# A change to a kernel

A Trainium2 kernel in raw Bass. Each change is traced through the code before it is run; then its result is given, and at the end why.

## The inputs

The reference program's inputs, by name, type and shape:

~~~text
x: float32 [6250, 256]
src: int32 [100000]
dst: int32 [100000]
edge_attr_64: float32 [100000, 64]
edge_type_6: int32 [100000]
edge_weight: float32 [100000]
node_type_3: int32 [6250]
L0_gnn_ln_g: float32 [256]
L0_gnn_ln_b: float32 [256]
L0_gnn_Wq: float32 [256, 256]
L0_gnn_bq: float32 [256]
L0_gnn_Wk: float32 [256, 256]
L0_gnn_bk: float32 [256]
L0_gnn_Wv: float32 [256, 256]
L0_gnn_bv: float32 [256]
L0_gnn_Wo: float32 [256, 256]
L0_gnn_bo: float32 [256]
L0_gnn_Wdk: float32 [256, 64]
L0_gnn_bdk: float32 [256]
L0_gnn_Wdv: float32 [256, 64]
L0_gnn_bdv: float32 [256]
L1_gnn_Wk: float32 [3, 256, 256]
L1_gnn_bk: float32 [3, 256]
L1_gnn_Wq: float32 [3, 256, 256]
L1_gnn_bq: float32 [3, 256]
L1_gnn_Wv: float32 [3, 256, 256]
L1_gnn_bv: float32 [3, 256]
L1_gnn_Wa: float32 [3, 256, 256]
L1_gnn_ba: float32 [3, 256]
L1_gnn_rel_pri: float32 [6, 4]
L1_gnn_rel_att: float32 [6, 4, 64, 64]
L1_gnn_rel_msg: float32 [6, 4, 64, 64]
L1_gnn_skip: float32 [3]
L1_gnn_ln_g: float32 [3, 256]
L1_gnn_ln_b: float32 [3, 256]
~~~

## The kernel

This version passes the check below. Parts that the changes do not touch are left out, as marked.

~~~python
from contextlib import ExitStack
import numpy as np
import concourse.bass as bass
from concourse import mybir
F32 = mybir.dt.float32
F32R = mybir.dt.float32r
BF16 = mybir.dt.bfloat16
I32 = mybir.dt.int32
ALU = mybir.AluOpType
ACT = mybir.ActivationFunctionType
AX = mybir.AxisListType.X
ds = bass.ds
P = 128
N, E, D, R = 6250, 100000, 256, 64
TYPES, RELS, HEADS = 3, 6, 4
DK = D // HEADS
HALF = D // P
EPS = 1e-5
CUTOFF = 5.0
SUB = 21
SEG = SUB * RELS
PER_GROUP = 6
GROUP = SUB * PER_GROUP
GROUPS = -(-N // GROUP)
SUBS = GROUPS * PER_GROUP
NP = GROUPS * GROUP
MINI = 16
MINIS = E // MINI
PER_PART = 800
EP = P * PER_PART
REAL_PARTS = E // PER_PART
T0, T1 = 4, 3
CH0, CH1 = T0 * P, T1 * P
U = 8
# ... lines 35 to 37 left out
PARTS = 3
Q_ROW = PARTS * D + 2
SUB_ROWS, SUB_COLS = 100, 3
# ... lines 41 to 44 left out
    def slot(self, depth):
        return self.off % depth
# ... lines 47 to 57 left out
def wait(eng, sem, item, lag=0, per=1, extra=0):
    value = item.count(lag, per, extra)
    if not (isinstance(value, int) and value <= 0):
        eng.wait_ge(sem, value)
def hold(eng, held, sem, value):
    eng.wait_ge(sem, value)
    eng.sem_inc(held, 1)
def wait_slot(eng, sems, item, dmas=1):
    eng.wait_ge(sems[item.slot(item.unroll)], item.round() * (16 * dmas))
# ... lines 67 to 85 left out
def run_chunks(eng, steps, stages):
    most = max(lag for lag, _ in stages)
    for s in range(2 * U):
        for lag, f in stages:
            if s >= lag:
                f(Item(s // U, s % U - lag, U))
    with eng.Fori(2, steps) as i:
        for u in range(U):
            for lag, f in stages:
                f(Item(i, u - lag, U))
    for e in range(most):
        for lag, f in stages:
            if e < lag:
                f(Item(steps, e - lag, U))
def halves(ap):
    return ap.rearrange("(c p) n -> p c n", p=P)
def build(nc, x, rec, edge_feat_t, node_type, w0, out):
    with ExitStack() as top:
        def sem(name):
            return nc.alloc_semaphore(name=name)
        def sems(name, n):
            return [sem(f"{name}{k}") for k in range(n)]
        def keep(name, shape, dt=F32):
            return top.enter_context(nc.sbuf_tensor(name, shape, dt))
        def dram(name, shape, dt=F32):
# ... lines 111 to 118 stand in the diff
        agg_d = dram("agg0_table", [(GROUPS + 1) * GROUP, D])
        x1_d, h1_d = dram("x1", [NP, D]), dram("h1", [NP, D])
        kv1_d = dram("kv1_table", [NP, 2 * D])
        qrel_d = dram("q_by_relation", [NP * RELS, D])
        acc_d = dram("acc1_table", [(SUBS + 1) * SEG, HEADS * (DK + 1)])
        ident = keep("ident", [P, P])
# ... lines 125 to 130 left out
        before = nc.snapshot_sems()
# ... lines 132 to 136 left out
        c.update(w1=w1, w1_loaded=w1_loaded)
        edges_0(nc, c)
        nc.clear_and_free_semaphores(nc.allocated_since(before))
        nc.all_engine_barrier()
        nodes_1(nc, c)
        edges_1(nc, c)
        nodes_out(nc, c)
# ... lines 144 to 149 stand in the diff
        rec_in = sb("rec_in", [P, PER_PART, 4], I32)
        rec_out = sb("rec_out", [P, PER_PART, 4])
        key = sb("key", [P, PER_PART])
# ... lines 153 to 207 stand in the diff
                def link(ins):
                    ins.then_inc(link_sem, 1)
                    links[0] += 1
                    dve.wait_ge(link_sem, links[0])
                dve.memset(half_pi[:], float(np.pi) / 2).then_inc(filled, 1)
# ... lines 213 to 215 left out
                for table, fill in ((c["lo0"], MINIS), (c["lo1"], MINIS), (c["n0"], 1), (c["n1"], 1)):
                    link(dve.memset(table, fill))
                dve.wait_ge(loaded, 16)
# ... lines 219 to 228 stand in the diff
                dve.tensor_copy(rec_out[:, :, 2], key[:])
                dve.wait_ge(cosine_ready, 1)
# ... lines 231 to 252 stand in the diff
                dve.tensor_reduce(lo0_f[:], lo_f.rearrange("o (g j) -> o g j", j=PER_GROUP), AX, ALU.min)
                link(dve.tensor_reduce(hi0_f[:], hi_f[:].rearrange("o (g j) -> o g j", j=PER_GROUP), AX, ALU.max))
                dve.tensor_copy(c["lo0"][:, 0:GROUPS], lo0_f[:])
                link(dve.tensor_tensor(hi0_f[:], hi0_f[:], lo0_f[:], ALU.subtract))
                m0, m1 = CH0 // MINI, CH1 // MINI
                a0, a1 = c["n0"][:, 0:GROUPS], c["n1"][:, 0:SUBS]
                link(dve.tensor_scalar(a0, hi0_f[:], float(m0 - 1), None, ALU.add))
                link(dve.tensor_scalar(a0, a0, m0.bit_length() - 1, None, ALU.arith_shift_right))
# ... lines 261 to 270 left out
def nodes_0(nc, c):
    sem, sems = c["sem"], c["sems"]
    w0 = c["w0"]
    UN = 4
    with ExitStack() as ctx:
        def sb(name, shape, dt=F32):
            return ctx.enter_context(nc.sbuf_tensor(name, shape, dt))
        def ps(name, shape):
            return ctx.enter_context(nc.psum_tensor(name, shape, F32))
# ... lines 280 to 291 left out
        kv = [sb(f"kv0{k}", [GROUP, 2 * D]) for k in range(4)]
# ... lines 293 to 313 left out
        held = sem("node0_held")
        with nc.Block() as block:
            @block.sync
            def _(sp):
# ... lines 318 to 325 left out
                def store_kv(it):
                    k = it.slot(4)
                    wait(sp, kv_ready, it)
                    sp.dma_start(c["kv0_d"][ds(it.index * GROUP, GROUP), :], kv[k][:]).then_inc(kv_stored[k], 16)
# ... lines 330 to 343 left out
            def _(pool):
                pool.wait_ge(w_loaded, 80)
                def residual(it):
                    k = it.slot(4)
                    wait(pool, h_ready, it)
                    if not (isinstance(it.i, int) and it.index < UN):
                        pool.wait_ge(xh_stored[k], it.round(0) * 16)
                    pool.tensor_tensor(xhs[k][:], xs[k][:], hs[k][:], ALU.add).then_inc(xh_sum, 1)
                    wait(pool, xh_sum, it)
                    pool.tensor_tensor(xhs[k][:], xhs[k][:], b_o[0:GROUP, :], ALU.add).then_inc(xh_ready, 1)
                def last_part(it):
                    k = it.slot(4)
                    wait(pool, q_second, it)
                    pool.tensor_tensor(q_parts[k][0:GROUP, 2 * D:3 * D], q_rest[k][:], q_parts[k][0:GROUP, D:2 * D],
                                       ALU.subtract).then_inc(q_last, 1)
                run_stages(pool, GROUPS, ((2, residual), (8, last_part)), UN)
            @block.scalar
            def _(act):
                act.wait_ge(w_loaded, 80)
                def root(a):
                    def f(it):
                        k = it.slot(4)
                        wait(act, mean_ready[a], it)
                        wait(act, shift_ready[a], it, 4)
                        act.activation(std[a][k][:], mv[a][k][:, 1:2], ACT.Sqrt,
                                       bias=c["eps"][0:GROUP, :]).then_inc(std_ready[a], 1)
# ... lines 370 to 403 left out
            def _(dve):
# ... lines 405 to 414 left out
                    def f(it):
                        k = it.slot(4)
                        if a == 0:
                            wait_slot(dve, x_loaded, it)
                        else:
                            wait(dve, h_ready, it)
                        dve.bn_stats(stat[a][k][:], src[k][:]).then_inc(stat_ready[a], 1)
                    return f
                def moments(a):
                    def f(it):
                        k = it.slot(4)
                        wait(dve, stat_ready[a], it)
                        dve.sem_inc(held, 1)
                        wait(dve, shift_ready[a], it, 4)
                        dve.sem_inc(held, 1)
                        dve.bn_aggr(mv[a][k][:], stat[a][k][:]).then_inc(mean_ready[a], 1)
                    return f
                def inverse(a):
                    def f(it):
                        k = it.slot(4)
                        wait(dve, std_ready[a], it)
                        wait(dve, h_ready if a == 0 else xn_ready, it, 4)
                        dve.reciprocal(rstd[a][k][:], std[a][k][:]).then_inc(rstd_ready[a], 1)
                    return f
                def offset(a):
                    def f(it):
                        k = it.slot(4)
                        wait(dve, rstd_ready[a], it)
                        dve.scalar_tensor_tensor(shift[a][k][:], mv[a][k][:, 0:1], -1.0, rstd[a][k][:],
                                                 ALU.mult, ALU.mult).then_inc(shift_ready[a], 1)
# ... lines 445 to 464 left out
            def _(pe):
                pe.wait_ge(w_loaded, 80)
                def turn(it):
                    k = it.slot(4)
                    wait(pe, xn_ready, it)
                    wait(pe, xnT_ready, it, 2, per=HALF)
                    for j in range(HALF):
                        ins = pe.transpose(xnT_p[k % 2][:, j, :], xn[k][:, j * P:(j + 1) * P],
                                           c["ident"][0:GROUP, 0:GROUP])
                    ins.then_inc(xnT_turned, 1)
                def project(it):
                    k = it.slot(4)
                    wait(pe, xnT_ready, it, per=HALF)
                    wait(pe, q_ready, it, 2)
                    wait(pe, kv_ready, it, 2)
                    for j in range(HALF):
                        pe.matmul(q_p[k % 2][:], xnT[k][:, j, :], w_qkv[:, j, 0:D], start=j == 0, stop=j == HALF - 1)
                    for j in range(HALF):
                        ins = pe.matmul(kv_p[k % 2][:], xnT[k][:, j, :], w_qkv[:, j, D:3 * D],
                                        start=j == 0, stop=j == HALF - 1)
                    ins.then_inc(qkv_summed, 1)
                run_stages(pe, GROUPS, ((4, turn), (5, project)), UN)
def edges_0(nc, c):
    sem, sems = c["sem"], c["sems"]
    w0 = c["w0"]
    with ExitStack() as ctx:
        def sb(name, shape, dt=F32):
            return ctx.enter_context(nc.sbuf_tensor(name, shape, dt))
        def ps(name, shape, dt=F32):
            return ctx.enter_context(nc.psum_tensor(name, shape, dt))
        PAIR = T0 // 2
        TILE_ORDER = tuple(h * PAIR + t for t in range(PAIR) for h in range(2))
        BIAS_REST = 32
# ... lines 498 to 502 left out
        rec = [sb(f"rec{k}", [P, T0, 4]) for k in range(U)]
        feat = [sb(f"feat{k}", [P, PAIR, P]) for k in range(U)]
        lead = [sb(f"feat_lead{k}", [P, PAIR, P], F32R) for k in range(2)]
        rest = [sb(f"feat_rest{k}", [P, PAIR, P], F32R) for k in range(2)]
        q_blk = [sb(f"q_blk{k}", [P, Q_ROW], BF16) for k in range(U)]
        keep = [sb(f"keep{k}", [GROUP, 1]) for k in range(U)]
        kv = [sb(f"kv{k}", [P, T0, 2 * D]) for k in range(U)]
# ... lines 510 to 525 left out
        lead_ready, rest_ready = sem("feat_lead_ready"), sem("feat_rest_ready")
        loaded, gathered = sems("edge0_loaded", U), sems("kv0_gathered", U)
        keep_ready, hot_ready, hot_w_ready = sem("keep_ready"), sem("hot_ready"), sem("hot_weighted")
        hotT_turned, hotT_ready = sem("hotT_turned"), sem("hotT_ready")
        gates_summed, gates_ready = sem("gates_summed"), sem("gates_ready")
        qe_ready, qk_ready, attn_ready = sem("qe_ready"), sem("qk_ready"), sem("attn_ready")
        attn_act_ready, weight_ready = sem("attn_act_ready"), sem("weight_ready")
        msg_ready, msg_summed, total_ready = sem("msg_ready"), sem("msg_summed"), sem("total_ready")
        stored, held = sem("total_stored"), sem("edge0_held")
        LOADS = 3
        def first_of(s):
            return q_blk[s][:, PARTS * D:Q_ROW].bitcast(F32)
        with nc.Block() as block:
            @block.sync
            def _(sp):
                sp.wait_ge(filled, 1)
                for h in range(2):
                    sp.dma_start(w_raw[h * R:(h + 1) * R, :], w0["w_edge"]).then_inc(w_loaded, 16)
                    for row in (h * R, h * R + BIAS_REST):
                        sp.dma_start(b_raw[row:row + 1, :], w0["b_edge"]).then_inc(w_loaded, 16)
                steps = chunk_steps(sp, c["steps0"])
                blk, k_in, first, n, at, quad, row, done = (
# ... lines 548 to 551 left out
                def load(it):
# ... lines 553 to 560 left out
                    col = sp.snap(quad, min_val=0, max_val=(EP - CH0) // T0)
# ... lines 562 to 564 left out
                    sp.sem_inc(held, 1)
                    sp.dma_start(rec[k][:], c["rec_d"][ds(edge, CH0), :].rearrange("(p t) f -> p t f", t=T0)
                                 ).then_inc(loaded[k], 16)
                    sp.dma_start(feat[k][:], c["edge_feat_t"][:, :, ds(col, P)]).then_inc(loaded[k], 16)
                    sp.dma_start(q_blk[k][:], c["q0_d"][ds(node * P, P), :]).then_inc(loaded[k], 16)
# ... lines 570 to 582 left out
                def store(it):
# ... lines 584 to 586 left out
                    sp.sem_inc(held, 1)
                    wait(sp, stored, it, 1, per=16)
                    sp.sem_inc(held, 1)
                    sp.dma_start(c["agg_d"][ds(b * GROUP, GROUP), :], total[k][:]).then_inc(stored, 16)
                run_chunks(sp, steps, ((0, load), (5, store)))
                sp.wait_ge(stored, Item(steps, -1, U).count(per=16))
                sp.sem_inc(held, 1)
                sp.wait_ge(c["w1_loaded"], 16 * len(c["w1"]))
# ... lines 595 to 622 stand in the diff
                def split_lead(it):
                    k, s = it.slot(2), it.slot(U)
                    wait_slot(act, loaded, it, LOADS)
                    wait(act, gates_summed, it, 2, per=T0)
                    act.copy(lead[k][:], feat[s][:]).then_inc(lead_ready, 1)
                def hot_out(it):
# ... lines 629 to 632 left out
                def attn_silu(it):
                    k = it.slot(2)
                    wait(act, attn_ready, it)
                    wait(act, weight_ready, it, 2)
                    act.activation(attn_act[k][:], attn[k][:], ACT.Silu).then_inc(attn_act_ready, 1)
                def gates_silu(half):
                    def f(it):
# ... lines 640 to 645 stand in the diff
                            act.activation(gates[k][:, t, :], gates_p[t][:], ACT.Silu).then_inc(gates_ready, 1)
                    return f
                def weigh_hot(it):
                    k = it.slot(2)
                    wait(act, weight_ready, it)
                    wait(act, msg_summed, it, 2)
                    for t in range(T0):
# ... lines 653 to 660 stand in the diff
                dve.memset(ones[:], 1.0).then_inc(filled, 1)
                for k in range(U):
                    dve.memset(total[k][:], 0.0).then_inc(filled, 1)
                dve.wait_ge(filled, U + 2)
                dve.tensor_copy(ones_r[:], ones[:])
                dve.tensor_copy(ident16[:], c["ident"][:])
# ... lines 667 to 671 left out
                dve.tensor_tensor(w_rest[:], w_raw[:], w_lead[:], ALU.subtract).then_inc(w_ready, 1)
                for h in range(2):
                    row = slice(h * R + BIAS_REST, h * R + BIAS_REST + 1)
                    dve.tensor_tensor(b_rows[row, :], b_raw[row, :], b_lead[row, :], ALU.subtract).then_inc(w_ready, 1)
                steps = chunk_steps(dve, c["steps0"])
                def one_hot(it):
                    s = it.slot(U)
                    wait_slot(dve, loaded, it, LOADS)
                    wait(dve, hot_w_ready, it, 4)
                    dve.scalar_tensor_tensor(hot[it.slot(4)][:],
                                             c["iota"][:].rearrange("p (o n) -> p o n", o=1).to_broadcast([P, T0, GROUP]),
                                             first_of(s), rec[s][:, :, 1:2].to_broadcast([P, T0, GROUP]),
                                             ALU.add, ALU.is_equal).then_inc(hot_ready, 1)
                def same_block(it):
# ... lines 686 to 688 left out
                    dve.tensor_tensor(keep[s][:], first_of(s)[0:GROUP], first_of(last)[0:GROUP],
                                      ALU.is_equal).then_inc(keep_ready, 1)
                def q_times_k(it):
                    k, s = it.slot(2), it.slot(U)
# ... lines 693 to 698 stand in the diff
                    dve.sem_inc(held, 1)
                    wait(dve, qk_ready, it)
                    dve.sem_inc(held, 1)
                    for t in range(T0):
                        ins = dve.tensor_tensor_reduce(qk[k][:, t, :], qk[k][:, t, :], gates[k][:, t, 0:D], 1.0, 0.0,
                                                       ALU.mult, ALU.add, attn[k][:, t:t + 1])
                    ins.then_inc(attn_ready, 1)
                def add_total(it):
# ... lines 707 to 709 left out
                    wait(dve, stored, it, U, per=16)
                    wait(dve, total_ready, it, 1)
                    dve.scalar_tensor_tensor(total[s][:], total[it.prev().slot(U)][:], keep[s][:],
                                             sum_p[:, k, :], ALU.mult, ALU.add).then_inc(total_ready, 1)
                def weights(it):
                    k, s = it.slot(2), it.slot(U)
                    wait(dve, attn_act_ready, it)
                    wait(dve, hot_w_ready, it, 2)
                    dve.tensor_tensor(weight[k][:], attn_act[k][:], rec[s][:, :, 3], ALU.mult).then_inc(weight_ready, 1)
                def messages(it):
                    k, s = it.slot(2), it.slot(U)
# ... lines 721 to 728 stand in the diff
                steps = chunk_steps(pe, c["steps0"])
                def turn(it):
                    wait(pe, hot_ready, it)
                    wait(pe, hotT_ready, it, 1)
                    for t in range(T0):
                        ins = pe.transpose(hotT_p[:, t, :], hot[it.slot(4)][:, t, :], ident16[:])
                    ins.then_inc(hotT_turned, 1)
                def edge_gates(it):
                    k = it.slot(2)
                    wait(pe, rest_ready, it)
                    for pair in range(PAIR):
                        for at in (2 * pair, 2 * pair + 1):
                            if not (isinstance(it.i, int) and it.index == 0):
                                pe.wait_ge(gates_ready, it.count(2, T0, at + 1))
# ... lines 743 to 749 left out
                        for t, rows in tiles:
                            pe.matmul(gates_p[t][:], rest[k][rows, pair, :], w_lead[rows, :],
                                      start=False, stop=True).then_inc(gates_summed, 1)
                def q_of_edges(it):
                    k, s = it.slot(2), it.slot(U)
                    wait(pe, hotT_ready, it)
                    wait(pe, qk_ready, it, 1)
# ... lines 757 to 761 left out
                def sum_messages(it):
                    k = it.slot(2)
                    wait(pe, hot_w_ready, it)
                    wait(pe, msg_ready, it)
# ... lines 766 to 771 left out
def nodes_1(nc, c):
    sem, sems = c["sem"], c["sems"]
    w0 = c["w0"]
    UN = 4
    KINDS = TYPES * HALF
    with ExitStack() as ctx:
        def sb(name, shape, dt=F32):
            return ctx.enter_context(nc.sbuf_tensor(name, shape, dt))
        def ps(name, shape):
            return ctx.enter_context(nc.psum_tensor(name, shape, F32))
        w_o, w_raw, a_raw, prior = (c["w1"][name] for name in ("w_o", "w_kvq1", "a_rel", "prior"))
# ... lines 783 to 801 left out
        kv = [sb(f"kv1{k}", [GROUP, 2 * D]) for k in range(4)]
# ... lines 803 to 815 left out
        loaded, bias_got = sems("node1_loaded", UN), sems("b_kvq_gathered", UN)
# ... lines 817 to 825 left out
        held = sem("node1_held")
        LOADS = 4
        with nc.Block() as block:
            @block.sync
            def _(sp):
                def load(it):
# ... lines 832 to 834 left out
                    sp.sem_inc(held, 1)
# ... lines 836 to 869 left out
            def _(pool):
                def gather(it):
                    k = it.slot(4)
                    wait_slot(pool, loaded, it, LOADS)
                    pool.sem_inc(held, 1)
                    wait(pool, q_ready, it, 4)
                    pool.sem_inc(held, 1)
                    pool.indirect_dma_start(bias[k][:], None, w0["b_kvq1"],
                                            bass.IndirectOffsetOnAxis(ap=kind_col[k][:], axis=0)
                                            ).then_inc(bias_got[k], 16)
                run_stages(pool, GROUPS, ((1, gather),), UN)
            @block.scalar
            def _(act):
# ... lines 883 to 922 left out
            def _(dve):
# ... lines 924 to 999 left out
            def _(pe):
# ... lines 1001 to 1021 left out
                def project(it):
# ... lines 1023 to 1026 left out
                    def sum_parts(dst, cols):
                        for a in range(KINDS):
                            lead, rest = (x[k][:, a // HALF, a % HALF, :] for x in (hT_lead, hT_rest))
# ... lines 1030 to 1058 left out
def edges_1(nc, c):
    sem, sems = c["sem"], c["sems"]
    w0 = c["w0"]
    with ExitStack() as ctx:
        def sb(name, shape, dt=F32):
            return ctx.enter_context(nc.sbuf_tensor(name, shape, dt))
        def ps(name, shape, dt=F32):
            return ctx.enter_context(nc.psum_tensor(name, shape, dt))
        spread_head = sb("spread_head", [HEADS * PARTS, HEADS, SEG], BF16)
        identity = sb("ident_bf16", [P, P], BF16)
        rec = [sb(f"rec1{k}", [P, T1, 4]) for k in range(U)]
# ... lines 1070 to 1072 left out
        kv = [sb(f"kv1c{k}", [P, T1, 2 * D]) for k in range(U)]
# ... lines 1074 to 1080 left out
        rest = [[sb(f"score_rest{k}{j}", [P, T1, HEADS]) for j in range(PARTS - 1)] for k in range(2)]
        parts = [sb(f"score_parts{k}", [P, T1, PARTS, HEADS], BF16) for k in range(2)]
        partsT = [sb(f"score_partsT{k}", [PARTS * HEADS, CH1], BF16) for k in range(2)]
        junk = [sb(f"masked_scores{k}", [SEG, HEADS, CH1]) for k in range(2)]
# ... lines 1085 to 1100 left out
        loaded, gathered = sems("edge1_loaded", U), sems("kv1_gathered", U)
        dist_ready, mask_ready, local_ready, hot_ready, hotT_ready = sem("dist1"), sem("mask1"), sem("local1"), sem("hot1"), sem("hotT1")
        qe_ready, qk_ready, score_ready = sem("qe1"), sem("qk1"), sem("score1")
# ... lines 1104 to 1109 left out
        stored, held = sem("acc_stored"), sem("edge1_held")
        LOADS = 4
# ... lines 1112 to 1172 left out
                def gather(it):
                    k = it.slot(U)
                    wait_slot(pool, loaded, it, LOADS)
                    pool.sem_inc(held, 1)
                    wait(pool, wv_ready, it, U)
                    pool.sem_inc(held, 1)
                    for t in range(T1):
                        pool.indirect_dma_start(
                            kv[k][:, t, :], None, c["kv1_d"],
                            bass.IndirectOffsetOnAxis(ap=rec[k][:, t, 0:1].bitcast(I32), axis=0)
                        ).then_inc(gathered[k], 16)
# ... lines 1184 to 1238 left out
                dve.tensor_copy(identity[:], c["ident"][:]).then_inc(filled, 1)
# ... lines 1240 to 1259 left out
                    def f(it):
                        k = it.slot(2)
                        if j == 0:
                            wait(dve, score_ready, it)
                            wait(dve, partsT_turned, it, 2)
                        else:
                            dve.wait_ge(split_ready, it.count(1, 4, 2 * j))
                        src = score[it.slot(4)] if j == 0 else rest[k][j - 1]
                        dve.tensor_copy(parts[k][:, :, j, :], src[:]).then_inc(split_ready, 1)
                    return f
                def rest_part(j):
                    def f(it):
                        k = it.slot(2)
                        dve.wait_ge(split_ready, it.count(1, 4, 2 * j + 1))
                        src = score[it.slot(4)] if j == 0 else rest[k][j - 1]
                        if j == 0:
                            dve.tensor_tensor(rest[k][0][:], src[:], parts[k][:, :, j, :],
                                              ALU.subtract).then_inc(split_ready, 1)
                        else:
                            dve.tensor_tensor(parts[k][:, :, j + 1, :], src[:], parts[k][:, :, j, :],
                                              ALU.subtract).then_inc(split_ready, 1)
                    return f
                def maxima(h):
                    def f(it):
                        k, s = it.slot(2), it.slot(U)
                        if h == 0:
                            wait(dve, spread_ready, it)
                            dve.sem_inc(held, 1)
                            wait(dve, mask_ready, it)
                            dve.sem_inc(held, 1)
                            wait(dve, top_ready, it, 2, per=HEADS)
                            dve.sem_inc(held, 1)
                            wait(dve, peak_ready, it, U)
                            dve.sem_inc(held, 1)
                        dve.tensor_tensor_reduce(junk[k][:, h, :], score_p[:, h, :], mask[it.slot(4)][:], 1.0, -BIG,
                                                 ALU.add, ALU.max, top[s][:, h:h + 1]).then_inc(top_ready, 1)
# ... lines 1296 to 1382 left out
def nodes_out(nc, c):
    sem, sems = c["sem"], c["sems"]
    w0 = c["w0"]
    UN = 8
    with ExitStack() as ctx:
        def sb(name, shape, dt=F32):
            return ctx.enter_context(nc.sbuf_tensor(name, shape, dt))
        def ps(name, shape):
            return ctx.enter_context(nc.psum_tensor(name, shape, F32))
# ... lines 1392 to 1432 left out
        loaded, typed_got = sems("out_loaded", UN), sems("typed_gathered", UN)
# ... lines 1434 to 1443 left out
        stored, held = sems("out_stored", UN), sem("out_held")
        LOADS, WEIGHTS = 5, 4
# ... lines 1446 to 1453 left out
        with nc.Block() as block:
            @block.sync
            def _(sp):
# ... lines 1457 to 1484 left out
            def _(pool):
                def gather(it):
                    k = it.slot(UN)
                    wait_slot(pool, loaded, it, LOADS)
                    pool.sem_inc(held, 1)
                    wait(pool, affine_ready, it, UN)
                    pool.sem_inc(held, 1)
                    pool.indirect_dma_start(typed[k][:], None, w0["typed"],
                                            bass.IndirectOffsetOnAxis(ap=kind_col[k][:], axis=0)
                                            ).then_inc(typed_got[k], 16)
                    wait(pool, res_ready, it, UN)
                    pool.tensor_tensor(xh[k][:], x1[k][:], h1[k][:], ALU.add).then_inc(xh_ready, 1)
# ... lines 1497 to 1517 left out
            def _(act):
# ... lines 1519 to 1542 left out
            def _(dve):
# ... lines 1544 to 1621 left out
                def variance(it):
# ... lines 1623 to 1626 left out
                    dve.sem_inc(held, 1)
# ... lines 1628 to 1633 left out
                def shifts(it):
                    k = it.slot(UN)
                    wait(dve, rstd_ready, it)
                    dve.scalar_tensor_tensor(shift[k][:], mv[k][:, 0:1], -1.0, rstd[k][:],
                                             ALU.mult, ALU.mult).then_inc(shift_ready, 1)
                def finish(it):
# ... lines 1640 to 1644 left out
                    dve.scalar_tensor_tensor(res[k][:], normed[k][:], count[k][:, 1:2], xh[k][:],
                                             ALU.mult, ALU.add).then_inc(res_ready, 1)
# ... lines 1647 to 1650 left out
            def _(pe):
                pe.wait_ge(w_loaded, 16 * WEIGHTS)
                pe.wait_ge(filled, 1)
                def turn(it):
# ... lines 1655 to 1661 left out
                    for pair in range(PAIRS):
                        if pair == 0:
                            wait(pe, meanT_act, it, 1, per=2)
# ... lines 1665 to 1674 left out
                def relate(it):
                    k = it.slot(2)
                    wait(pe, meanT_act, it, per=2)
# ... lines 1678 to 1694 left out
def device_arrays(a):
    def f(name):
        return np.ascontiguousarray(a[name])
# ... lines 1698 to 1701 left out
    rec = np.empty((EP, 4), np.int32)
# ... lines 1703 to 1707 left out
    prior = np.empty((P, HALF, RELS), np.float32)
# ... lines 1709 to 1721 left out
    return {
        "x": padded(f("x"), NP),
        "rec": rec,
        "edge_feat_t": np.ascontiguousarray(
            padded(f("edge_attr_64"), EP).reshape(EP // T0, 2, T0 // 2, R).transpose(1, 3, 2, 0)).reshape(
                2 * R, T0 // 2, EP // T0),
        "node_type": padded(f("node_type_3").astype(np.int32, copy=False), NP)[None, :],
        "w_qkv": np.concatenate([f("L0_gnn_Wq").T, f("L0_gnn_Wk").T, f("L0_gnn_Wv").T], 1),
        "b_qkv": np.concatenate([f("L0_gnn_bq"), f("L0_gnn_bk"), f("L0_gnn_bv")])[None, :],
        "b_o": f("L0_gnn_bo")[None, :],
        "gamma_t": np.ascontiguousarray(f("L0_gnn_ln_g").reshape(HALF, P).T),
        "beta_t": np.ascontiguousarray(f("L0_gnn_ln_b").reshape(HALF, P).T),
        "w_edge": np.concatenate([f("L0_gnn_Wdk").T, f("L0_gnn_Wdv").T], 1),
# ... lines 1735 to 1740 stand in the diff
        "b_kvq1": np.concatenate([f("L1_gnn_bk"), f("L1_gnn_bv"), f("L1_gnn_bq")], 1),
        "a_rel": a_rel,
        "m_rel": m_rel,
        "prior": prior,
        "par1": par1.reshape(2 * P, 3 * SUBS),
        "spread_head": spread_head.reshape(PARTS * HEADS, HEADS, SEG).astype(mybir.dt.np(BF16)),
# ... lines 1747 to 1764 left out
~~~

## The check

Each version is built for the chip and then run in the instruction-level simulator with its race detector on. The run must end, and the outputs must be finite and agree with the reference within bounds. A version can fail by a data race, a semaphore race, a deadlock, NaN or inf, wrong values, a read of memory that it has not written, or a refusal by the build. The simulator fills memory that was never written with NaN and refuses most reads of bytes that still belong to an earlier tile.

## Change 1, to the kernel above

~~~diff
--- before.py
+++ after.py
@@ -111,8 +111,7 @@
             return nc.dram_tensor(name, shape, dt, kind="Internal").ap()
         rec_d = dram("edge_records", [EP, 4])
         key_d = dram("segment_keys", [1, EP])
-        span_d = dram("mini_spans", [2, MINIS])
-        range_d = dram("block_ranges", [2, SUBS])
+        reach_d = dram("mini_reach", [2 * REAL_PARTS, PER_PART // MINI])
         q0_d = dram("q0_table", [GROUPS * P, Q_ROW], BF16)
         kv0_d = dram("kv0_table", [NP, 2 * D])
         xh_d = dram("x_plus_h", [NP, D])
@@ -144,6 +143,7 @@
 def prepare(nc, c):
     sem = c["sem"]
     w0 = c["w0"]
+    ROW = PER_PART // MINI
     with ExitStack() as ctx:
         def sb(name, shape, dt=F32):
             return ctx.enter_context(nc.sbuf_tensor(name, shape, dt))
@@ -153,55 +153,82 @@
         clip = sb("clip", [P, PER_PART])
         cosine = sb("cosine", [P, PER_PART])
         half_pi = sb("half_pi", [P, 1])
-        span = sb("span", [REAL_PARTS, 2, PER_PART // MINI])
-        span_all = sb("span_all", [SUB_ROWS, 2, MINIS])
+        span = sb("span", [REAL_PARTS, 2, ROW])
+        inner = sb("inner", [REAL_PARTS, 2, ROW])
+        order = sb("order", [REAL_PARTS, 2, REAL_PARTS])
+        ends = sb("ends", [P, 2, REAL_PARTS])
+        carry = sb("carry", [REAL_PARTS, 2])
+        junk = sb("junk", [P, 2, REAL_PARTS])
+        reach = sb("reach", [REAL_PARTS, 2, ROW])
+        outer = sb("outer", [P, 2, REAL_PARTS])
         begin = sb("begin", [SUB_ROWS, SUB_COLS])
         end = sb("end", [SUB_ROWS, SUB_COLS])
-        reach = sb("reach", [SUB_ROWS, MINIS])
-        junk = sb("junk", [SUB_ROWS, MINIS])
+        full = sb("full", [SUB_ROWS, 2, SUB_COLS])
+        row_of = sb("row_of", [SUB_ROWS, 2, SUB_COLS], I32)
+        fine = sb("fine", [SUB_ROWS, 2, SUB_COLS, ROW])
+        partial = sb("partial", [SUB_ROWS, 2, SUB_COLS])
         edge_range = sb("edge_range", [SUB_ROWS, 2, SUB_COLS])
         row = sb("row", [1, 2, SUBS])
         lo_f, hi_f, len_f = row[:, 0, :], sb("hi_f", [1, SUBS]), sb("len_f", [1, SUBS])
         lo0_f, hi0_f = sb("lo0_f", [1, GROUPS]), sb("hi0_f", [1, GROUPS])
         total = sb("total", [1, 2])
         total_i = sb("total_i", [1, 2], I32)
+        ends_p = ctx.enter_context(nc.psum_tensor("ends_p", [P, 2, REAL_PARTS], F32))
+        row_p = [ctx.enter_context(nc.psum_tensor(f"row_p{a}", [1, SUBS], F32)) for a in range(2)]
         loaded, consts_loaded = sem("prep_loaded"), sem("prep_consts")
         filled = sem("prep_filled")
         clipped, cosine_ready = sem("prep_clipped"), sem("prep_cosine")
-        span_ready, span_stored, span_back = sem("span_ready"), sem("span_stored"), sem("span_back")
+        inner_ready, ends_spread = sem("inner_ready"), sem("ends_spread")
+        reach_ready, reach_stored = sem("reach_ready"), sem("reach_stored")
+        rows_ready, fine_got = sem("rows_ready"), sem("fine_got")
         rec_ready, stored = sem("rec_ready"), sem("prep_stored")
-        range_ready, range_stored, row_back = sem("range_ready"), sem("range_stored"), sem("row_back")
+        range_ready, range_turned = sem("range_ready"), sem("range_turned")
         link_sem = sem("prep_chain")
         with nc.Block() as block:
             @block.sync
             def _(sp):
                 sp.dma_start(rec_in[:], c["rec"].rearrange("(p t) f -> p t f", p=P)).then_inc(loaded, 16)
+                sp.dma_start(c["ident"][:], w0["ident"]).then_inc(consts_loaded, 16)
+                sp.dma_start(order[:], w0["order"]).then_inc(consts_loaded, 16)
                 sp.dma_start(begin[:], w0["begin"]).then_inc(consts_loaded, 16)
-                sp.dma_start(c["ident"][:], w0["ident"]).then_inc(consts_loaded, 16)
                 sp.dma_start(c["iota"][:], w0["iota"].to_broadcast([P, GROUP])).then_inc(consts_loaded, 16)
-                sp.wait_ge(span_ready, 2)
-                sp.dma_start(c["span_d"].rearrange("a (p m) -> p a m", p=REAL_PARTS),
-                             span[:]).then_inc(span_stored, 16)
-                sp.wait_ge(span_stored, 16)
-                sp.dma_start(span_all[:], c["span_d"].rearrange("a (o n) -> o a n", o=1)
-                             .to_broadcast([SUB_ROWS, 2, MINIS])).then_inc(span_back, 16)
+                sp.wait_ge(reach_ready, 2)
+                sp.dma_start(c["reach_d"].rearrange("(a p) m -> p a m", p=REAL_PARTS),
+                             reach[:]).then_inc(reach_stored, 16)
                 sp.wait_ge(rec_ready, 1)
                 sp.dma_start(c["rec_d"].rearrange("(p t) f -> p t f", p=P), rec_out[:]).then_inc(stored, 16)
                 sp.dma_start(c["key_d"].rearrange("o (p t) -> (o p) t", p=P), key[:]).then_inc(stored, 16)
-                sp.wait_ge(range_ready, SUB_COLS)
-                with nc.allow_non_contiguous_dma(reason="a few hundred single numbers"):
-                    sp.dma_start(c["range_d"].rearrange("a (q p) -> p a q", p=SUB_ROWS),
-                                 edge_range[:]).then_inc(range_stored, 16)
-                sp.wait_ge(range_stored, 16)
-                sp.dma_start(row[:], c["range_d"].rearrange("(o a) n -> o a n", o=1)).then_inc(row_back, 16)
-                sp.wait_ge(row_back, 16)
                 sp.wait_ge(stored, 32)
+            @block.gpsimd
+            def _(pool):
+                pool.wait_ge(rows_ready, 2)
+                pool.wait_ge(reach_stored, 16)
+                for a in range(2):
+                    for col in range(SUB_COLS):
+                        pool.indirect_dma_start(
+                            fine[:, a, col, :], None, c["reach_d"],
+                            bass.IndirectOffsetOnAxis(ap=row_of[:, a, col:col + 1], axis=0)).then_inc(fine_got, 16)
             @block.scalar
             def _(act):
                 act.wait_ge(clipped, 1)
                 act.wait_ge(filled, 1)
                 act.activation(cosine[:], clip[:], ACT.Sin, bias=half_pi[:],
                                scale=-float(np.pi) / CUTOFF).then_inc(cosine_ready, 1)
+            @block.tensor
+            def _(pe):
+                pe.wait_ge(consts_loaded, 64)
+                pe.wait_ge(inner_ready, 2)
+                for a in range(2):
+                    ins = pe.matmul(ends_p[:, a, :], inner[:, a, ROW - 1:ROW].to_broadcast([REAL_PARTS, P]),
+                                    c["ident"][0:REAL_PARTS, 0:REAL_PARTS], start=True, stop=True)
+                ins.then_inc(ends_spread, 1)
+                pe.wait_ge(range_ready, 1)
+                for a in range(2):
+                    for col in range(SUB_COLS):
+                        ins = pe.matmul(row_p[a][:, col * SUB_ROWS:(col + 1) * SUB_ROWS],
+                                        edge_range[:, a, col:col + 1], c["ident"][0:SUB_ROWS, 0:SUB_ROWS],
+                                        start=True, stop=True)
+                ins.then_inc(range_turned, 1)
             @block.vector
             def _(dve):
                 links = [0]
@@ -219,10 +246,37 @@
                 dst, src, kind = rec_in[:, :, 1], rec_in[:, :, 0], rec_in[:, :, 2]
                 weight = rec_in[:, :, 3].bitcast(F32)
                 minis = rec_in[0:REAL_PARTS, :, 1].rearrange("p (m e) -> p m e", e=MINI)
-                dve.tensor_reduce(span[:, 0, :], minis, AX, ALU.max).then_inc(span_ready, 1)
-                dve.tensor_reduce(span[:, 1, :], minis, AX, ALU.min).then_inc(span_ready, 1)
+                dve.tensor_reduce(span[:, 0, :], minis, AX, ALU.max)
+                link(dve.tensor_reduce(span[:, 1, ::-1], minis, AX, ALU.min))
+                dve.tensor_tensor_scan(inner[:, 0, :], span[:, 0, :], span[:, 0, :], -1.0,
+                                       ALU.max, ALU.max).then_inc(inner_ready, 1)
+                dve.tensor_tensor_scan(inner[:, 1, :], span[:, 1, :], span[:, 1, :], 1e9,
+                                       ALU.min, ALU.min).then_inc(inner_ready, 1)
                 link(dve.scalar_tensor_tensor(clip[:], weight, -1.0, weight, ALU.mult, ALU.max))
                 dve.tensor_scalar(clip[:], clip[:], CUTOFF, None, ALU.min).then_inc(clipped, 1)
+                dve.wait_ge(consts_loaded, 64)
+                dve.wait_ge(ends_spread, 1)
+                link(dve.tensor_copy(ends[:], ends_p[:]))
+                dve.tensor_tensor_reduce(junk[0:REAL_PARTS, 0, :], ends[0:REAL_PARTS, 0, :], order[:, 0, :], 1.0, -1.0,
+                                         ALU.add, ALU.max, carry[:, 0:1])
+                link(dve.tensor_tensor_reduce(junk[0:REAL_PARTS, 1, :], ends[0:REAL_PARTS, 1, :], order[:, 1, :], 1.0,
+                                              1e9, ALU.add, ALU.min, carry[:, 1:2]))
+                dve.tensor_scalar(reach[:, 0, :], inner[:, 0, :], carry[:, 0:1], None, ALU.max).then_inc(reach_ready, 1)
+                dve.tensor_scalar(reach[:, 1, :], inner[:, 1, :], carry[:, 1:2], None, ALU.min).then_inc(reach_ready, 1)
+                link(dve.tensor_scalar(end[:], begin[:], float(SUB), None, ALU.add))
+                dve.tensor_tensor_scan(outer[:, 0, :], ends[:, 0, :], ends[:, 0, :], -1.0, ALU.max, ALU.max)
+                back = ends[:, 1, ::-1]
+                link(dve.tensor_tensor_scan(outer[:, 1, :], back, back, 1e9, ALU.min, ALU.min))
+                for a, bound, op in ((0, begin, ALU.is_lt), (1, end, ALU.is_ge)):
+                    for col in range(SUB_COLS):
+                        link(dve.tensor_scalar(junk[0:SUB_ROWS, 0, :], outer[0:SUB_ROWS, a, :], bound[:, col:col + 1], 0.0,
+                                               op, ALU.add, accum_out=full[:, a, col:col + 1]))
+                dve.tensor_scalar(row_of[:, 0, :], full[:, 0, :], float(REAL_PARTS - 1), None,
+                                  ALU.min).then_inc(rows_ready, 1)
+                link(dve.tensor_scalar(edge_range[:, 1, :], full[:, 1, :], -1.0, float(2 * REAL_PARTS - 1),
+                                       ALU.mult, ALU.add))
+                dve.tensor_scalar(row_of[:, 1, :], edge_range[:, 1, :], float(REAL_PARTS), None,
+                                  ALU.max).then_inc(rows_ready, 1)
                 dve.tensor_copy(rec_out[:, :, 0].bitcast(I32), src)
                 dve.tensor_copy(rec_out[:, :, 1], dst)
                 link(dve.scalar_tensor_tensor(key[:], dst, float(RELS), kind, ALU.mult, ALU.add))
@@ -231,22 +285,17 @@
                 link(dve.tensor_scalar(cosine[:], cosine[:], 0.5, 0.5, ALU.mult, ALU.add))
                 dve.scalar_tensor_tensor(rec_out[:, :, 3], weight, CUTOFF, cosine[:],
                                          ALU.is_lt, ALU.mult).then_inc(rec_ready, 1)
-                dve.wait_ge(consts_loaded, 48)
-                link(dve.tensor_scalar(end[:], begin[:], float(SUB), None, ALU.add))
-                dve.wait_ge(span_back, 16)
-                link(dve.tensor_tensor_scan(reach[:], span_all[:, 0, :], span_all[:, 0, :], -1.0, ALU.max, ALU.max))
-                for col in range(SUB_COLS):
-                    ins = dve.tensor_scalar(junk[:], reach[:], begin[:, col:col + 1], 0.0, ALU.is_lt, ALU.add,
-                                            accum_out=edge_range[:, 0, col:col + 1])
-                    link(ins)
-                back = span_all[:, 1, ::-1]
-                link(dve.tensor_tensor_scan(reach[:], back, back, 1e9, ALU.min, ALU.min))
-                for col in range(SUB_COLS):
-                    ins = dve.tensor_scalar(junk[:], reach[:], end[:, col:col + 1], 0.0, ALU.is_ge, ALU.add,
-                                            accum_out=edge_range[:, 1, col:col + 1])
-                    ins.then_inc(range_ready, 1)
-                    dve.wait_ge(range_ready, col + 1)
-                dve.wait_ge(row_back, 16)
+                dve.wait_ge(fine_got, 16 * 2 * SUB_COLS)
+                for a, bound, op in ((0, begin, ALU.is_lt), (1, end, ALU.is_ge)):
+                    for col in range(SUB_COLS):
+                        link(dve.tensor_scalar(junk[0:SUB_ROWS, 0, 0:ROW], fine[:, a, col, :], bound[:, col:col + 1], 0.0,
+                                               op, ALU.add, accum_out=partial[:, a, col:col + 1]))
+                link(dve.scalar_tensor_tensor(partial[:], full[:], float(ROW), partial[:], ALU.mult, ALU.add))
+                dve.tensor_scalar(edge_range[:], partial[:], float(MINIS), None, ALU.min).then_inc(range_ready, 1)
+                dve.wait_ge(range_turned, 1)
+                dve.tensor_copy(row[:, 0, :], row_p[0][:])
+                dve.tensor_copy(row[:, 1, :], row_p[1][:]).then_inc(range_ready, 1)
+                dve.wait_ge(range_ready, 2)
                 link(dve.tensor_scalar(hi_f[:], row[:, 1, :], -1.0, float(MINIS), ALU.mult, ALU.add))
                 link(dve.tensor_tensor(len_f[:], hi_f[:], lo_f, ALU.subtract))
                 dve.tensor_copy(c["lo1"][:, 0:SUBS], lo_f)
@@ -595,28 +644,20 @@
             @block.gpsimd
             def _(pool):
                 steps = chunk_steps(pool, c["steps0"])
-                def gather(ts):
-                    def f(it):
-                        k = it.slot(U)
-                        if ts[0] == 0:
-                            wait_slot(pool, loaded, it, LOADS)
-                            pool.sem_inc(held, 1)
-                            wait(pool, msg_ready, it, U)
-                            pool.sem_inc(held, 1)
-                        for t in ts:
-                            pool.indirect_dma_start(
-                                kv[k][:, t, :], None, c["kv0_d"],
-                                bass.IndirectOffsetOnAxis(ap=rec[k][:, t, 0:1].bitcast(I32), axis=0)
-                            ).then_inc(gathered[k], 16)
-                    return f
-                def split_rest(it):
-                    k, s = it.slot(2), it.slot(U)
-                    wait(pool, lead_ready, it)
+                def gather(it):
+                    k = it.slot(U)
+                    wait_slot(pool, loaded, it, LOADS)
                     pool.sem_inc(held, 1)
-                    wait(pool, gates_summed, it, 2, per=T0)
+                    wait(pool, qk_ready, it, U)
                     pool.sem_inc(held, 1)
-                    pool.tensor_tensor(rest[k][:], feat[s][:], lead[k][:], ALU.subtract).then_inc(rest_ready, 1)
-                run_chunks(pool, steps, ((0, gather((0, 1))), (1, split_rest), (0, gather((2, 3)))))
+                    wait(pool, msg_ready, it, U)
+                    pool.sem_inc(held, 1)
+                    for t in range(T0):
+                        pool.indirect_dma_start(
+                            kv[k][:, t, :], None, c["kv0_d"],
+                            bass.IndirectOffsetOnAxis(ap=rec[k][:, t, 0:1].bitcast(I32), axis=0)
+                        ).then_inc(gathered[k], 16)
+                run_chunks(pool, steps, ((0, gather),))
             @block.scalar
             def _(act):
                 steps = chunk_steps(act, c["steps0"])
@@ -640,6 +681,7 @@
                         k = it.slot(2)
                         if half == 0:
                             wait(act, msg_ready, it, 2)
+                            wait(act, attn_ready, it, 2)
                         for at in (2 * half, 2 * half + 1):
                             t = TILE_ORDER[at]
                             act.wait_ge(gates_summed, it.count(1, T0, at + 1))
@@ -653,8 +695,8 @@
                         ins = act.activation(hot_w[k][:, t, :], hot[it.slot(4)][:, t, :], ACT.Copy,
                                              scale=weight[k][:, t:t + 1])
                     ins.then_inc(hot_w_ready, 1)
-                run_chunks(act, steps, ((1, hot_out), (1, gates_silu(0)), (0, split_lead), (2, attn_silu),
-                                        (1, gates_silu(1)), (2, weigh_hot)))
+                run_chunks(act, steps, ((1, hot_out), (0, split_lead), (2, attn_silu), (1, gates_silu(1)),
+                                        (2, weigh_hot), (0, gates_silu(0))))
             @block.vector
             def _(dve):
                 dve.memset(b_raw[:], 0.0).then_inc(filled, 1)
@@ -693,6 +735,11 @@
                     wait(dve, qe_ready, it)
                     wait_slot(dve, gathered, it, T0)
                     dve.tensor_tensor(qk[k][:], qe_p[:], kv[s][:, :, 0:D], ALU.mult).then_inc(qk_ready, 1)
+                def split_rest(it):
+                    k, s = it.slot(2), it.slot(U)
+                    wait(dve, lead_ready, it)
+                    wait(dve, gates_summed, it, 2, per=T0)
+                    dve.tensor_tensor(rest[k][:], feat[s][:], lead[k][:], ALU.subtract).then_inc(rest_ready, 1)
                 def scores(it):
                     k = it.slot(2)
                     wait(dve, gates_ready, it, per=T0)
@@ -721,8 +768,8 @@
                     wait(dve, msg_summed, it, 2)
                     dve.tensor_tensor(msg[k][:], kv[s][:, :, D:2 * D], gates[k][:, :, D:2 * D],
                                       ALU.mult).then_inc(msg_ready, 1)
-                run_chunks(dve, steps, ((0, one_hot), (2, q_times_k), (2, scores), (2, messages), (2, weights),
-                                        (0, same_block), (3, add_total)))
+                run_chunks(dve, steps, ((2, q_times_k), (2, messages), (2, scores), (0, one_hot), (0, same_block),
+                                        (0, split_rest), (2, weights), (3, add_total)))
             @block.tensor
             def _(pe):
                 pe.wait_ge(w_ready, 3)
@@ -1735,6 +1782,9 @@
         "b_edge": np.concatenate([f("L0_gnn_bdk"), f("L0_gnn_bdv")])[None, :],
         "ident": np.eye(P, dtype=np.float32),
         "iota": np.arange(GROUP, dtype=np.float32)[None, :],
+        "order": np.ascontiguousarray(np.stack([np.where(np.tri(REAL_PARTS, k=-1) > 0, 0.0, -1e9),
+                                                np.where(np.tri(REAL_PARTS, k=-1).T > 0, 0.0, 1e9)],
+                                               1).astype(np.float32)),
         "begin": np.ascontiguousarray((SUB * np.arange(SUBS, dtype=np.float32)).reshape(SUB_COLS, SUB_ROWS).T),
         "w_o": f("L0_gnn_Wo").T,
         "w_kvq1": np.concatenate([f("L1_gnn_Wk"), f("L1_gnn_Wv"), f("L1_gnn_Wq")], 2).reshape(TYPES * D, 3 * D),
~~~

### Trace

1. Hunks in order.
   - DRAM: `span_d` and `range_d` go, `reach_d` [250, 50] comes.
   - `prepare` buffers: `inner`, `order`, `ends`, `carry`, `outer`, `fine`, `row_of`, PSUM `ends_p` and `row_p[0..1]`; new semaphores.
   - `prepare` streams: SP stores `reach`; Pool issues six gathers; PE gets two groups of matmuls; DVE gets scans, counts and copies.
   - `edges_0` Pool: `gather` whole, with a new `qk_ready` wait; `split_rest` leaves.
   - `edges_0` ACT: `gates_silu(0)` gains `attn_ready` lag 2 and moves to stage lag 0.
   - `edges_0` DVE: takes `split_rest`; `messages` moves ahead of `scores`.
   - Host array `order` [125, 2, 125].

2. Sizes. GROUPS = 50, SUBS = 300, MINIS = 6250, REAL_PARTS = 125, ROW = 50. The 50,000-byte `span_all` goes and the new SBUF rows are at most about 1.2 KB each, so space shrinks. `ends_p` takes 1000 bytes and each `row_p` 1200, each within a 2 KiB bank.

3. Are the row ends right? `inner[:, 0, 49]` is the row maximum. `span[:, 1, ::-1]` is written reversed, and `inner[:, 1, 49]`, the end of the running minimum, is the row minimum. The matmul has K = 125, M = 128, N = 125 against the identity, so `ends_p[m, a, n]` is row n's end on every partition. PE waits for `consts_loaded` 64 (four DMAs) and `inner_ready` 2 (two increments). Both groups are single matmuls with `start=True`. The PSUM page of the Trainium skill says that clears bits, not data, so the second does not harm the first.

4. Carry: for row p, `order[:, 0]` is 0 for columns below p and -1e9 otherwise, so the maximum is over earlier rows, floor -1. `order[:, 1]` keeps later rows for the minimum. Row 0 gets -1 and row 124 gets 1e9. `reach` then holds the running maximum forwards and the running minimum backwards.

5. Counts: `full[:, 0]` counts whole rows below `begin`, and the row fetched is min(full, 124). For full = 125, 6250 + 50 = 6300 is clipped to 6250. For the end, table row 249 - full, floored at 125, is row 124 - full of the second plane. The values agree with a search over all minis. The six gathers add 96 and DVE waits `16 * 2 * SUB_COLS` = 96. Pool waits `rows_ready` 2 and `reach_stored` 16, so the index and table bytes exist. No fault.

6. Turning: `row_p[a][0, col*100 + r]` = `edge_range[r, a, col]`, which matches `begin` reshaped (3, 100).T. `range_ready` reaches 1 before PE, and 2 only after `range_turned`, so neither wait can be met by the wrong increment. `prepare` holds.

7. `kv[k]` reuse: readers are `q_times_k` and `messages`. `gather` waits `qk_ready` and `msg_ready`, both lag U. Closed by those lines.

8. `gates[k]` reuse: readers of item s-2 are `messages` and `scores`. `gates_silu(0)(s)` waits `msg_ready` and `attn_ready` lag 2, and half 1 follows on ACT. The write-after-read side is closed.

9. Deadlock? ACT step s: hot_out(s-1), split_lead(s), attn_silu(s-2), gates_silu(1)(s-1), weigh_hot(s-2), gates_silu(0)(s). DVE step s: q_times_k, messages, scores for s-2, then one_hot(s), same_block(s), split_rest(s), weights(s-2), add_total(s-3). `split_rest(s)` needs `split_lead(s)`, which sits before `attn_silu`, which needs `scores(s-2)`, which needs `gates_silu(1)(s-2)` of step s-1. With `edge_gates` at lag 1 on PE nothing cycles. The PE stage list is in the left-out lines 766 to 771.

10. Read-after-write of `gates`: who orders `messages` after the SiLU now? The whole of `messages` is printed between its header and the hunk: `k, s = ...`, `wait(dve, msg_summed, it, 2)`, then the `tensor_tensor` reading `gates[k][:, :, D:2 * D]`. The wait `wait(dve, gates_ready, it, per=T0)` is in `scores`. Before, `scores` ran first and covered `messages`. Now the order is `(2, q_times_k), (2, messages), (2, scores)`, and `q_times_k` waits only `qe_ready` and `gathered`. The covering wait comes one stage late.

11. Could another chain close it? For a middle item i, `messages(i)` follows `qe_ready(i)`. PE's `edge_gates(i+1)` waits for all four `gates_ready` of item i, through `it.count(2, T0, at + 1)` for at = 0..3. If it precedes `q_of_edges(i)` on PE, the read is ordered indirectly. The deciding list is left out.

12. Last item L. In the drain, no stage runs for an item after L, so there is no `edge_gates(L+1)`. ACT drain 0: `hot_out(L)`, `attn_silu(L-1)`, `gates_silu(1)(L)`, `weigh_hot(L-1)`. `q_of_edges(L)` waits `hotT_ready(L)`, which `hot_out(L)` releases before `gates_silu(1)(L)`, and `qk_ready(L-1)`. DVE's preceding `weights(L-1)` waits `attn_act_ready(L-1)`, also before that SiLU. `msg_summed(L-2)` needs `weigh_hot(L-2)`, one ACT step earlier still. So DVE drain 1 may run `q_times_k(L)` and then `messages(L)` while ACT still writes two tiles of `gates[L % 2]`. Only a `sum_messages(L-1)` placed before `q_of_edges(L)` on PE would close it, through `hot_w_ready(L-1)`; that order is not printed.

13. `rest[k]`: `split_rest` waits `lead_ready` and `gates_summed` lag 2, and PE waits `rest_ready`. `feat[s]` has its new reader on DVE; `load`'s waits are left out, but `gates_summed` for the item follows both readers.

14. Weighing: the rewrite of `prepare` traces clean, and the reuse waits in `edges_0` were extended with care. The exposed place is `messages` reading `gates` ahead of the only direct `gates_ready` wait. Unless the unseen PE order covers even the drain, two accesses to the same SBUF bytes on ACT and DVE stay unordered. The forecast is a data race there.

Verdict before the run: it fails with a data race (chance of passing: 36 in 100).

### Result

The version failed with a data race.

~~~text
RaceCondition: Single-core race (core 0)
READ(gates0) without proper synchronization with prior op WRITE(gates0) which is Activation instruction #407, but this READ is only synchronized with Activation instructions through #406.
Prior Instruction I-3955 : ACT Activation wait:S[gates_summed]>=3 out=[dt.float32@gates0_set+512:[[2048, 128], [1, 512]]] in=[dt.float32@gates_p1_set:[[512, 128], [1, 512]], 0, 1, 0] func=ActivationFunctionType.Silu  update:S[gates_ready]++1
Current Instruction I-4692 : DVE TensorTensor out=[dt.float32@msg0_set:[[1024, 128], [1, 1024]]] in=[dt.float32@kv0_set+256:[[2048, 128], [512, 4], [1, 256]], dt.float32@gates0_set+256:[[2048, 128], [512, 4], [1, 256]]] op=AluOpType.mult  update:S[msg_ready]++1
~~~

## Trying a fix

Step 10 found it: `messages` reads gates0 before the `gates_ready` wait in `scores`. The unsynchronized write, Activation #407, waits `gates_summed` >= 3, so it is item 0's third tile, `gates_p1`, in `gates_silu(1)`. Synchronization through #406 misses it. `messages` needs its own full wait.

~~~diff
--- before.py
+++ after.py
@@ -767,4 +767,5 @@
                     k, s = it.slot(2), it.slot(U)
                     wait(dve, msg_summed, it, 2)
+                    wait(dve, gates_ready, it, per=T0)
                     dve.tensor_tensor(msg[k][:], kv[s][:, :, D:2 * D], gates[k][:, :, D:2 * D],
                                       ALU.mult).then_inc(msg_ready, 1)
~~~

The wait counts all four SiLU increments of the item, so both halves are ordered before the multiply, in the drain too. Later `gates_ready` increments follow the counted ones on ACT. `scores` already needed this count immediately afterwards, and nothing that ACT needs comes between, so a new deadlock is unlikely. No space is added. The remaining risk is a second fault in the moved stages, or behind left-out lines of `load`, that the race hid. Chance of passing: 85 in 100.

The patched version passed the check.

The run confirms that an own `gates_ready` wait in `messages` is enough for the check; the patched version was not run on a chip. The patch cures the fault. The multiply reads all four tiles, so the full count is no excess, and it gives up only the unsafe overlap with ACT's writes. One sentence before the run was too broad: the multiply between the two waits raises `msg_ready`, which ACT does wait for, but in `gates_silu(0)` only two items later, so the added wait closes no cycle there. The new stage order stays; putting `messages` back after `scores` would also order the read, but would take back that part of the change. The left-out lines of `load` raised no failure.

## Why change 1 failed

The rule, from the message and the code: a read of bytes that another engine writes must be ordered after the write, by a wait on the reading engine that covers the writer's increment or through a chain of waits over other engines. In the passing kernel `scores` ran ahead of `messages` on DVE, and its `gates_ready` wait protected both stages.

A chip would be exposed too: the Trainium skill's architecture page says that engines synchronise only through semaphores, so DVE may multiply stale gates. Not run on a chip.

The trace in hindsight. The forecast of the trace was right, and step 10 decided it. Step 11 left open an indirect cover through PE's `edge_gates`, whose stage order is left out; the message settles that nothing covers item 0. Step 12 looked for the exposure at the last item, which no run shows; the reported pair is already at item 0. Step 9's stage lag for `edge_gates` rested on the left-out PE list. The preparation rewrite, steps 3 to 6, stands in the patched version too and raised no failure there.

To carry over. When stages on one engine are reordered, list for each moved stage the waits that earlier stages made on its behalf, and check from the first item on that each buffer it reads is still ordered after its producer, by a wait ahead of the read or through a chain of waits.
